# A change to a kernel

A Trainium2 kernel in raw Bass. Each change is traced through the code before it is run; then its result is given, and at the end why.

## The inputs

From the reference program:

~~~python
kernel_name = 'mk_xattn_ffn_d2_seqx_r8_3b5448'
~~~

The reference program's inputs, by name, type and shape:

~~~text
x: float32 [4, 256, 512]
ctx_4096: float32 [4, 1601, 512]
L0_xattn_Wq_d: float32 [512, 64]
L0_xattn_W_qk: float32 [64, 512]
L0_xattn_Wkv_d: float32 [512, 32]
L0_xattn_Wv_u: float32 [32, 512]
L0_ffn_weight_q: int32 [512, 512]
L0_ffn_scale: float32 [512, 4]
L0_ffn_zero_point: float32 [512, 4]
L0_ffn_bias: float32 [512]
L1_xattn_Wq: float32 [1536, 512]
L1_xattn_Wk: float32 [384, 512]
L1_xattn_Wv: float32 [384, 512]
L1_xattn_Wo: float32 [512, 1536]
L1_ffn_W: float32 [512, 512]
L1_ffn_b: float32 [512]
L1_ffn_A: float32 [512, 32]
L1_ffn_Bmat: float32 [32, 512]
L1_ffn_LiMEs: float32 [8, 32]
~~~

## The kernel

This version passes the check below. Parts that the changes do not touch are left out, as marked.

~~~python
from contextlib import ExitStack
import concourse.bass as bass
from concourse import mybir
F32 = mybir.dt.float32
F32R = mybir.dt.float32r
I32 = mybir.dt.int32
ALU = mybir.AluOpType
ACT = mybir.ActivationFunctionType
AX = mybir.AxisListType.X
ds = bass.ds
P = 128
BANK = 512
B, T, D = 4, 256, 512
NC = 1601
DC = D // P
TT = T // P
# ... lines 17 to 19 left out
H1, KV1, HD1 = 16, 4, 96
# ... lines 21 to 23 left out
GC = G * T
QT = GC // P
R, NE = 32, 8
ONE = 1
# ... lines 28 to 32 left out
class Chain:
    def __init__(self, engine, sem, per, b=0):
        self.engine, self.sem, self.n = engine, sem, 0
        self.base = b * per + ONE if per else 0
    def mark(self, ins):
        self.n += 1
        ins.then_inc(self.sem, 1)
# ... lines 40 to 46 stand in the diff
    chain.mark(dve.tensor_scalar(v[:, 0:1], mv[:, 0, 1:2], EPS, None, ALU.add))
    chain.link(dve.bn_aggr(mv[:, 1, :], st[:, 1, :]))
    chain.link(dve.tensor_scalar(v[:, 1:2], mv[:, 1, 1:2], EPS, None, ALU.add))
# ... lines 50 to 55 stand in the diff
    last = None
    for i in range(TT):
        last = dve.tensor_scalar(out[:, i, :], x[:, i, :], mv[:, i, 0:1], y[:, i:i + 1], ALU.subtract, ALU.mult)
        if i < TT - 1:
            chain.link(last)
    return last
LN_STEPS = 6 + 2 + 9 + TT - 1
def build(nc, A, out):
    q_scr = nc.dram_tensor("q_scr", (B, NG, 2, HD1, GC), F32, kind="Internal").ap()
    x_scr = nc.dram_tensor("x_scr", (B, P, TT * D), F32, kind="Internal").ap()
    lt_scr = nc.dram_tensor("lt_scr", (B, P, DC * T), F32, kind="Internal").ap()
    y_scr = nc.dram_tensor("y_scr", (B, P, TT * D), F32, kind="Internal").ap()
    z_scr = nc.dram_tensor("z_scr", (B, R, T), F32, kind="Internal").ap()
    with ExitStack() as ctx:
        ident = ctx.enter_context(nc.sbuf_tensor("ident", [P, P], F32))
        ps = ctx.enter_context(nc.psum_tensor("ps", [P, 8 * BANK], F32))
        ln = {n: ctx.enter_context(nc.sbuf_tensor(f"ln_{n}", s, F32)) for n, s in
              (("st", [P, TT, 6]), ("mv", [P, TT, 2]), ("v", [P, TT]), ("t", [P, TT]), ("u", [P, TT]), ("y", [P, TT]))}
        wo_scr = nc.dram_tensor("wo_turned", (H1 // G, HD1, G * D), F32, kind="Internal").ap()
        latent_attention_and_ffn(nc, A, ident, ps, ln, q_scr, x_scr, lt_scr)
        wkvh = ctx.enter_context(nc.sbuf_tensor("wkvh", [P, DC, 2 * KV1 * HD1], F32R))
        wkvl = ctx.enter_context(nc.sbuf_tensor("wkvl", [P, DC, 2 * KV1 * HD1], F32R))
        w1T = ctx.enter_context(nc.sbuf_tensor("w1T", [P, DC, D], F32))
        h8all = ctx.enter_context(nc.sbuf_tensor("h8all", [P, B, NE], F32))
        dlall = ctx.enter_context(nc.sbuf_tensor("dlall", [P, B, NE], F32))
        turn_weights(nc, A, ident, ps, wkvh, wkvl, wo_scr, w1T)
        grouped_attention(nc, A, ident, ps, ln, q_scr, x_scr, lt_scr, y_scr, z_scr,
                          wkvh, wkvl, wo_scr, w1T, h8all, dlall)
        mixture(nc, A, ident, ps, y_scr, z_scr, h8all, dlall, out)
def latent_attention_and_ffn(nc, A, ident, ps, ln, q_scr, x_scr, lt_scr):
    NP = 4
    rows = [BANK, BANK, BANK, NC - 3 * BANK]
    KT = -(-NC // P)
# ... lines 89 to 95 left out
    with ExitStack() as ctx:
        def sb(name, shape, dt=F32):
            return ctx.enter_context(nc.sbuf_tensor(name, shape, dt))
        def sem(name):
            return ctx.enter_context(nc.semaphore(name))
        in_loop = []
        def counted(name):
            in_loop.append(sem(name))
            return in_loop[-1]
        wqn = sb("wqn", [P, H1 * HD1 // P, D])
        w0i = sb("w0i", [P, DC, D], I32)
        w0n = sb("w0n", [P, DC, D])
        w0s = sb("w0s", [P, DC, D // P])
        w0z = sb("w0z", [P, DC, D // P])
        bias0 = sb("bias0", [P, D])
# ... lines 111 to 114 left out
        w0T = sb("w0T", [P, DC, D])
        wqT = sb("wqT", [P, DC, H1 * HD1])
        xa = sb("xa", [P, TT, D])
        xah = sb("xah", [P, TT, D])
        xaT = sb("xaT", [P, DC, T])
        x = sb("x", [P, TT, D])
        xh = sb("xh", [P, TT, D])
# ... lines 122 to 139 left out
        xa_in, x_in = counted("xa_in"), counted("x_in")
# ... lines 141 to 145 left out
        xh_done, xT_tp, xT_a, xT_d = counted("xh_ready"), counted("x_turned"), counted("xT_by_act"), counted("xT_by_dve")
# ... lines 147 to 158 left out
        def bank(i, n=BANK):
            return ps[:, i * BANK:i * BANK + n]
# ... lines 161 to 169 left out
        def _(sp):
            sp.dma_start(w0i[:, :, :], A["L0_ffn_weight_q"].rearrange("(a p) i -> p a i", p=P)).then_inc(w_0, 16)
            sp.dma_start(w0s[:, :, :], A["L0_ffn_scale"].rearrange("(a p) i -> p a i", p=P)).then_inc(w_0, 16)
            sp.dma_start(w0z[:, :, :], A["L0_ffn_zero_point"].rearrange("(a p) i -> p a i", p=P)).then_inc(w_0, 16)
            sp.dma_start(wqn[:, :, :], A["L1_xattn_Wq"].rearrange("(a p) i -> p a i", p=P)).then_inc(w_q, 16)
# ... lines 175 to 177 left out
            sp.dma_start(wqd[:, :, :], A["L0_xattn_Wq_d"].rearrange("(c p) n -> p c n", p=P)).then_inc(w_small, 16)
            for r in range(3):
                sp.dma_start(wqk[:, :, r * HD0:(r + 1) * HD0],
                             A["L0_xattn_W_qk"].rearrange("l (h e) -> l h e", e=HD0)).then_inc(w_small, 16)
                sp.dma_start(wkv[:, :, r * HD0:(r + 1) * HD0],
                             A["L0_xattn_Wkv_d"].rearrange("(c p) n -> p c n", p=P)).then_inc(w_small, 16)
# ... lines 184 to 188 left out
            with sp.Fori(0, B) as b:
                for p in range(NP):
                    sp.wait_ge(ctx_tp, ONE + b * 16 + 4 * max(p - 1, 0))
                    r0 = p * BANK
                    if rows[p] == BANK:
                        src = A["ctx_4096"][ds(b, 1), r0:r0 + BANK, :].rearrange("o (a p) d -> p (o a) d", p=P)
                        sp.dma_start(cnat[:, p % 2, :, :], src).then_inc(ctx_in[p % 2], 16)
                    else:
                        src = A["ctx_4096"][ds(b, 1), r0:r0 + rows[p], :].rearrange("o p d -> p (o d)")
                        sp.dma_start(cnat[0:rows[p], p % 2, 0, :], src).then_inc(ctx_in[p % 2], 16)
                    if p in (0, 3):
                        sp.wait_ge(*((xah_done, ONE + b) if p == 0 else (x1_st, ONE + b * 32)))
                        sp.dma_start((xa if p == 0 else x)[:, :, :],
                                     A["x"][ds(b, 1), :, :].rearrange("o (t p) d -> p (o t) d", p=P))\
                            .then_inc(xa_in if p == 0 else x_in, 16)
# ... lines 204 to 207 left out
        def _(pool):
# ... lines 209 to 222 left out
        def _(pe):
            pe.wait_ge(const, 9)
            pe.wait_ge(w_deq, 1)
            for n in range(4 + 12):
# ... lines 227 to 230 left out
                for c in range(DC):
                    src = w0n[:, n, c * P:(c + 1) * P] if n < 4 else wqn[:, n - 4, c * P:(c + 1) * P]
                    tp = pe.transpose(ps[:, (n % 2) * BANK + c * P:(n % 2) * BANK + (c + 1) * P], src, ident[:, :])
                tp.then_inc(w_tp, 1)
            pe.wait_ge(w_ev, 16)
            pe.wait_ge(w_small, 16 * 12)
            def turn_ctx(e, p):
# ... lines 238 to 242 left out
                for c in range(DC):
                    for t in range(-(-rows[p] // P)):
                        m = min(P, rows[p] - t * P)
                        tp = pe.transpose(ps[:, c * BANK + t * P:c * BANK + t * P + m],
                                          cnat[0:m, p % 2, t, c * P:(c + 1) * P], ident[0:m, 0:m])
                    tp.then_inc(ctx_tp, 1)
# ... lines 249 to 258 left out
            def turn_c(e, p):
# ... lines 260 to 265 left out
                for t in range(-(-rows[p] // P)):
                    m = min(P, rows[p] - t * P)
                    tp = pe.matmul(bank(M2)[0:m, t * HD0:(t + 1) * HD0], cf[:, t * P:t * P + m],
                                   ident[0:HD0, 0:HD0], start=True, stop=True)
                tp.then_inc(cnat_tp, 1)
            def turn_rows(src, turned):
                for half in range(2):
                    for c in range(2):
                        for t in range(TT):
                            tp = pe.transpose(bank(M0 + half)[:, c * T + t * P:c * T + (t + 1) * P],
                                              src[:, t, (2 * half + c) * P:(2 * half + c + 1) * P], ident[:, :])
                    tp.then_inc(turned, 1)
# ... lines 278 to 281 left out
            def turn_x(e, k, more):
                pe.wait_ge(xh_done, ONE + e * 2 + k + 1)
# ... lines 284 to 459 left out
        def _(act):
            for n in range(0, 16, 2):
# ... lines 462 to 465 left out
                act.copy(dst, bank(0).rearrange("p (c m) -> p c m", c=DC)).then_inc(w_ev, 1)
            def turned_ctx(e, p):
                for c in (0, 2):
                    act.wait_ge(ctx_tp, ONE + e * 16 + 4 * p + c + 1)
                    act.wait_ge(c_mm, ONE + e * 4 + p)
                    act.copy(cT[:, c, 0:rows[p]], bank(c, rows[p])).then_inc(ctxT_a, 1)
            def copy_c(e, p):
# ... lines 473 to 475 left out
                act.copy(cf[:, 0:rows[p]], bank(OB)[0:HD0, 0:rows[p]]).then_inc(cf_done, 1)
            def turned_xa(e):
                act.wait_ge(xaT_tp, ONE + e * 2 + 1)
                act.wait_ge(cq_mm, ONE + e)
                act.copy(xaT[:, 0:2, :], bank(M0).rearrange("p (c m) -> p c m", c=2)).then_inc(xaT_a, 1)
            def turned_x(e, k):
# ... lines 482 to 486 left out
                act.copy(xT[:, 0:2, :], bank(M0).rearrange("p (c m) -> p c m", c=2)).then_inc(xT_a, 1)
            def copy_queries(e, hp):
                act.wait_ge(a_mm, ONE + e * 8 + hp + 1)
                act.copy(ast[0:HD1, hp * BANK:(hp + 1) * BANK], bank(M0 + hp % 2)[0:HD1, :]).then_inc(ahi, 1)
            def rows_of(e, g):
                for half in range(2):
                    act.wait_ge(row_mm, ONE + e * 8 + 2 * g + half + 1)
                    act.mul(ast[HD1:HD1 + 1, g * GC + half * BANK:g * GC + (half + 1) * BANK],
                            bank(M0 + half)[HD1:HD1 + 1, :], -1.0).then_inc(row_done, 1)
# ... lines 496 to 502 left out
            def attend(e):
                for g in range(NG):
# ... lines 505 to 515 left out
                    act.copy(osb[:, :], bank(OB)).then_inc(o_done, 1)
            def between(e, f):
# ... lines 518 to 523 left out
                if f is not None:
# ... lines 525 to 528 left out
                    act.copy(cq[:, :], bank(M2)[0:LQ, 0:T]).then_inc(cq_done, 1)
# ... lines 530 to 539 left out
                if e is not None:
                    for hp in range(8):
                        act.wait_ge(q_mm, ONE + e * 8 + hp + 1)
                        act.wait_ge(q_st[hp % 2], ONE + e * 128 + 32 * (hp // 2))
                        act.copy(qst[:, hp % 2, 0, :], bank(M0 + hp % 2)[0:HD1, :]).then_inc(qhi, 1)
# ... lines 545 to 564 left out
        def _(dve):
# ... lines 566 to 578 left out
            def turned_ctx(e, p):
                for c in (1, 3):
                    dve.wait_ge(ctx_tp, ONE + e * 16 + 4 * p + c + 1)
                    dve.wait_ge(c_mm, ONE + e * 4 + p)
                    dve.tensor_copy(cT[:, c, 0:rows[p]], bank(c, rows[p])).then_inc(ctxT_d, 1)
            def split_c(e, p):
                lo = cst[HD0:2 * HD0, p * BANK:p * BANK + rows[p]]
                dve.wait_ge(cf_done, ONE + e * 4 + p + 1)
                dve.tensor_tensor(lo, bank(OB)[HD0:2 * HD0, 0:rows[p]], lo, ALU.subtract).then_inc(cst_done, 1)
# ... lines 588 to 598 left out
            def normalise(chain, e, k):
                dve.wait_ge(xT_tp, ONE + e * 4 + 2 * k)
                layernorm(dve, chain, xh, x, ln["st"], ln["mv"], ln["v"], ln["t"], ln["u"], ln["y"])\
                    .then_inc(xh_done, 1)
# ... lines 603 to 613 left out
            def split_queries(e, hp):
                lo = ast[2 * HD0:3 * HD0, hp * BANK:(hp + 1) * BANK]
                dve.wait_ge(ahi, ONE + e * 8 + hp + 1)
                dve.tensor_tensor(lo, bank(M0 + hp % 2)[2 * HD0:3 * HD0, :], lo, ALU.subtract).then_inc(alo, 1)
# ... lines 618 to 628 left out
            def attended(chain, e, g):
                dve.wait_ge(bd_mm, ONE + e * NG + g + 1)
                if g == 0:
                    dve.wait_ge(x_in, ONE + e * 16 + 16)
# ... lines 633 to 663 left out
            def between(chain, e, f):
# ... lines 665 to 702 left out
                for hp in range(8):
# ... lines 704 to 706 left out
                    if e is not None:
                        dve.wait_ge(qhi, ONE + e * 8 + hp + 1)
                        dve.tensor_tensor(qst[:, hp % 2, 1, :], bank(M0 + hp % 2)[0:HD1, :], qst[:, hp % 2, 0, :],
                                          ALU.subtract).then_inc(qlo, 1)
# ... lines 711 to 722 left out
def turn_weights(nc, A, ident, ps, wkvh, wkvl, wo_scr, w1T):
    with ExitStack() as ctx:
        def sem(name):
            return ctx.enter_context(nc.semaphore(name))
        W = KV1 * HD1
        wk = ctx.enter_context(nc.sbuf_tensor("wk_rows", [P, 2, W // P, D], F32))
        wo = ctx.enter_context(nc.sbuf_tensor("wo_rows", [P, DC, H1 * HD1], F32))
        w1 = ctx.enter_context(nc.sbuf_tensor("w1_rows", [P, DC, D], F32))
        woT = ctx.enter_context(nc.sbuf_tensor("woT_all", [HD1, H1, D], F32))
        kv_in, w1_in, wo_in = sem("kv_rows_in"), sem("w1_rows_in"), sem("wo_rows_in")
        tp, hi, done, wo_st = sem("rows_turned"), sem("rows_hi"), sem("rows_copied"), sem("wo_stored")
        NKV = 2 * W // P
        block = ctx.enter_context(nc.Block())
        def bank(i):
            return ps[:, i * BANK:(i + 1) * BANK]
        N = NKV + DC + H1
        @block.sync
        def _(sp):
            for i, name in enumerate(("L1_xattn_Wk", "L1_xattn_Wv")):
                sp.dma_start(wk[:, i, :, :], A[name].rearrange("(a p) i -> p a i", p=P)).then_inc(kv_in, 16)
            sp.dma_start(w1[:, :, :], A["L1_ffn_W"].rearrange("(a p) i -> p a i", p=P)).then_inc(w1_in, 16)
            sp.dma_start(wo[:, :, :], A["L1_xattn_Wo"].rearrange("(a p) i -> p a i", p=P)).then_inc(wo_in, 16)
# ... lines 745 to 750 left out
        def _(pe):
            for n in range(N):
# ... lines 753 to 757 left out
                for c in range(DC):
                    if n < NKV:
                        src = wk[:, n // 3, n % 3, c * P:(c + 1) * P]
                    elif n < NKV + DC:
                        src = w1[:, n - NKV, c * P:(c + 1) * P]
                    else:
                        h = n - NKV - DC
                        src = wo[:, c, h * HD1:(h + 1) * HD1]
                    m = pe.transpose(bank(n % 2)[0:src.shape[1], c * P:(c + 1) * P], src, ident[:, :])
                m.then_inc(tp, 1)
        @block.scalar
        def _(act):
            for n in range(N):
                act.wait_ge(tp, n + 1)
                src = bank(n % 2).rearrange("p (c m) -> p c m", c=DC)
                if n < NKV:
                    act.copy(wkvh[:, :, n * P:(n + 1) * P], src).then_inc(hi, 1)
                elif n % 2:
                    act.wait_ge(done, n)
                    dst = w1T[:, :, (n - NKV) * P:(n - NKV + 1) * P] if n < NKV + DC else woT[:, n - NKV - DC, :]
                    if n >= NKV + DC:
                        src = bank(n % 2)[0:HD1, :]
                    act.copy(dst, src).then_inc(done, 1)
        @block.vector
        def _(dve):
            for n in range(N):
                src = bank(n % 2).rearrange("p (c m) -> p c m", c=DC)
                if n < NKV:
                    dve.wait_ge(hi, n + 1)
                    dve.tensor_tensor(wkvl[:, :, n * P:(n + 1) * P], src, wkvh[:, :, n * P:(n + 1) * P], ALU.subtract)\
                        .then_inc(done, 1)
                elif n % 2 == 0:
                    dve.wait_ge(tp, n + 1)
                    dve.wait_ge(done, n)
                    dst = w1T[:, :, (n - NKV) * P:(n - NKV + 1) * P] if n < NKV + DC else woT[:, n - NKV - DC, :]
                    if n >= NKV + DC:
                        src = bank(n % 2)[0:HD1, :]
                    dve.tensor_copy(dst, src).then_inc(done, 1)
def grouped_attention(nc, A, ident, ps, ln, q_scr, x_scr, lt_scr, y_scr, z_scr, wkvh, wkvl, wo_scr, w1T, h8all,
# ... lines 797 to 802 stand in the diff
    keys = [P] * (KT - 1) + [NK - (KT - 1) * P]
    cuts = widths(NK, 4)
    NI = QT * len(cuts)
    RING = (KV1 - 1) * NI + KV1 * (1 + TT * G)
    XW = rows[-1] + 1
    with ExitStack() as ctx:
        def sb(name, shape, dt=F32):
            return ctx.enter_context(nc.sbuf_tensor(name, shape, dt))
        def sem(name):
            return ctx.enter_context(nc.semaphore(name))
        in_loop = []
        def counted(name):
            in_loop.append(sem(name))
            return in_loop[-1]
        kh = sb("kh", [HD1 + 1, KV1, NK + 1], F32R)
        kl = sb("kl", [HD1, KV1, NK + 1], F32R)
        vh = sb("vh", [P, KT, KV1, HD1 + 1], F32R)
        vl = sb("vl", [P, KT, KV1, HD1 + 1], F32R)
# ... lines 821 to 827 stand in the diff
        o = sb("o1", [P, GC])
        rec = sb("rec1", [P, G * TT])
        pm = sb("pm1", [P, QT, NP])
        mx = sb("mx1", [P, QT])
        aw = sb("aw", [P, DC, R])
        liT = sb("liT", [R, NE])
        bias8 = sb("bias8", [P, NE])
        zb = sb("zb", [R, T])
        one = sb("one", [HD1 + 1, 2])
        w_small, const = sem("w_small1"), sem("const1")
        wo_in = counted("wo_in")
        x_in, piece_in = counted("x1_in"), counted("piece_in")
        q_in = [counted("q_in0"), counted("q_in1")]
        tp, xh_done, xl_done = counted("piece_turned"), counted("piece_hi"), counted("piece_lo")
        k_mm, khi, klo, v_mm, vhi, v_done = counted("k_product"), counted("k_hi"), counted("k_lo"), counted("v_product"), counted("v_hi"), counted("v_lo")
        mx_mm, mx_done = counted("first_max_scores1"), counted("first_max_part1")
        ring_mm, ring_done, mxr_done = counted("ring_product"), counted("ring_read"), counted("max_ready1")
        row_mm, row_done = counted("max_turned1"), counted("max_row1")
        s_mm, phi, exp_done = counted("scores1"), counted("probs_hi"), counted("probs1")
        plo_d, plo_p = counted("probs_lo_by_dve"), counted("probs_lo_by_pool")
        av_mm, o_done = counted("values1"), counted("o_copied1")
        n_done, xT_tp, xT_a, xT_d = counted("x_normal"), counted("x_turned1"), counted("xT1_by_act"), counted("xT1_by_dve")
        z_mm, z_done, h8_mm, h8_done = counted("z_product"), counted("z_copied"), counted("h8_product"), counted("h8_kept")
        dl_mm, dl_done, h_mm, h_done = counted("dl_product"), counted("dl_kept"), counted("h_product"), counted("h_added")
        y_st, z_st = counted("y_stored"), counted("z_stored")
        step = counted("dve_step1")
        block = ctx.enter_context(nc.Block())
# ... lines 855 to 861 stand in the diff
        ph, pl = parts[:, 0, :, 0:GC], parts[:, 1, :, 0:GC]
        pf = xT[:, :, :].rearrange("p (h c) m -> p h (c m)", h=2)
        def beside(kv):
            maxima = [("max", kv + 1, i) for i in range(NI)] if kv + 1 < KV1 else []
            if kv < 1:
                return maxima
            order, maxima = maxima[:6] + [("sum", kv - 1, 0)], maxima[6:]
            for i in range(TT * G):
                order += maxima[:2] + [("out", kv - 1, i)]
                maxima = maxima[2:]
            return order + maxima
        ring = {}
        for kv in range(KV1 + 1):
            for item in beside(kv):
                ring[item] = len(ring)
        assert len(ring) == RING
        @block.sync
        def _(sp):
            sp.dma_start(aw[:, :, :], A["L1_ffn_A"].rearrange("(c p) r -> p c r", p=P)).then_inc(w_small, 16)
            with nc.allow_non_contiguous_dma(reason="256 values"):
                sp.dma_start(liT[:, :], A["L1_ffn_LiMEs"].rearrange("e r -> r e")).then_inc(w_small, 16)
            sp.dma_start(bias8[:, :], A["L1_ffn_b"][0:NE].rearrange("(a n) -> a n", a=1).to_broadcast([P, NE]))\
                .then_inc(w_small, 16)
            with sp.Fori(0, B) as b:
                def load_q(kv):
                    for part, q in ((0, qh[0:HD1, kv % 2, :]), (1, ql[:, kv % 2, :])):
                        sp.dma_start(q.bitcast(F32), q_scr[ds(b, 1), kv, part, :, :].rearrange("o p n -> p (o n)"))\
                            .then_inc(q_in[kv % 2], 16)
                def load_wo(kv):
# ... lines 891 to 911 stand in the diff
                        load_q(1)
                    if p == 3:
                        load_wo(0)
                sp.wait_ge(y_st, ONE + b * 16)
                sp.dma_start(x[:, :, :].rearrange("p a b -> p (a b)"),
                             x_scr[ds(b, 1), :, :].rearrange("o p n -> p (o n)")).then_inc(x_in, 16)
# ... lines 918 to 925 left out
        def _(pool):
# ... lines 927 to 934 left out
            with pool.Fori(0, B) as b:
                for n in range(KV1 * KT):
                    m = keys[n % KT]
                    pool.wait_ge(exp_done, ONE + b * KV1 * KT * 2 + 2 * n + 2)
                    pool.tensor_tensor(pl[0:m, n % 2, BANK:GC], pf[0:m, 1, :],
                                       ph[0:m, n % 2, BANK:GC].bitcast(F32), ALU.subtract).then_inc(plo_p, 1)
        @block.tensor
        def _(pe):
            pe.wait_ge(w_small, 48)
# ... lines 944 to 957 stand in the diff
                n = 0
                for l, r in ((0, 0), (1, 0), (0, 1)):
                    for c in range(DC):
# ... lines 961 to 965 left out
            def keys_of(e, p, kv):
                if kv == 0:
                    pe.wait_ge(xl_done, ONE + e * NP + p + 1)
                n, i = rows[p] + rows[p] % 2, p * KV1 + kv
                if i >= 2:
                    pe.wait_ge(klo, ONE + e * NP * KV1 + i - 1)
                else:
                    pe.wait_ge(o_done, ONE + e * KV1 * 2)
                three(bank(OB + i % 2)[0:HD1, 0:n],
                      lambda l, c: (wkvh, wkvl)[l][:, c, kv * HD1:(kv + 1) * HD1],
                      lambda r, c: (xh, xl)[r][:, p % 2, c, 0:n], lambda: None).then_inc(k_mm, 1)
            def first_max(e, p, j):
                n = p * QT + j
                if j == 0:
                    pe.wait_ge(khi, ONE + e * NP * KV1 + p * KV1 + 1)
                    if p == 0:
                        pe.wait_ge(q_in[0], ONE + e * 64 + 32)
                    if p + 1 < NP:
                        pe.wait_ge(xl_done, ONE + e * NP + p + 2)
                if n >= 4:
                    pe.wait_ge(mx_done, ONE + e * NP * QT + n - 3)
                k = rows[p] + rows[p] % 2
                pe.matmul(bank(j % 4)[:, 0:k], qh[0:HD1, 0, j * P:(j + 1) * P], kh[0:HD1, 0, p * T:p * T + k],
                          start=True, stop=True).then_inc(mx_mm, 1)
            def values_of(e, p):
                items = iter(range(QT))
                def fill():
                    j = next(items, None)
                    if j is not None:
                        first_max(e, p, j)
                for t in range(-(-rows[p] // P)):
                    i, m = 2 * p + t, min(P, rows[p] - t * P)
# ... lines 998 to 1008 left out
                    three(bank(M0 + i % 2)[0:m, 0:W],
                          lambda l, c: (xh, xl)[l][:, p % 2, c, t * P:t * P + m],
                          lambda r, c: (wkvh, wkvl)[r][:, c, W:2 * W], fill).then_inc(v_mm, 1)
                for _ in range(QT):
                    fill()
            def ring_item(e, kind, kv, i):
                n = ring[kind, kv, i]
                at = bank(M0 + n % 2)
                if n >= 2:
                    pe.wait_ge(ring_done, ONE + e * RING + n - 1)
                if kind == "max":
                    if i == 0:
                        pe.wait_ge(q_in[kv % 2], ONE + e * 64 + 32 * (kv // 2 + 1))
                    if i < 2:
                        pe.wait_ge(row_done, ONE + e * 2 * KV1 + 2 * kv)
                    j, (k0, _, k) = i // len(cuts), cuts[i % len(cuts)]
                    mm = pe.matmul(at[:, 0:k], qh[0:HD1, kv % 2, j * P:(j + 1) * P],
                                   kh[0:HD1, kv, k0:k0 + k], start=True, stop=True)
                elif kind == "sum":
                    pe.wait_ge(row_done, ONE + e * 2 * KV1 + 2 * min(kv + 2, KV1))
                    pe.wait_ge(o_done, ONE + e * 2 * KV1 + 2 * kv + 2)
                    for j in range(QT):
                        mm = pe.matmul(at[:, j:j + 1], o[HD1:HD1 + 1, j * P:(j + 1) * P], one[HD1:HD1 + 1, 0:1],
                                       start=True, stop=True)
                else:
                    if i == 0:
                        pe.wait_ge(wo_in, ONE + e * 16 * KV1 + 16 * (kv + 1))
                    h, t = i // TT, i % TT
                    mm = pe.matmul(at, o[0:HD1, h * T + t * P:h * T + (t + 1) * P], woT[:, h, :],
                                   start=True, stop=True)
                mm.then_inc(ring_mm, 1)
# ... lines 1040 to 1079 left out
            def attend(e):
                pe.wait_ge(klo, ONE + (e + 1) * NP * KV1)
                pe.wait_ge(mx_done, ONE + (e + 1) * NP * QT)
                for kv in range(KV1):
                    items = iter(beside(kv))
                    def fill():
                        item = next(items, None)
                        if item:
                            ring_item(e, *item)
# ... lines 1089 to 1099 left out
            def turn_x(e, f):
# ... lines 1101 to 1103 left out
                for half in range(2):
                    for c in range(2):
                        for t in range(TT):
                            mm = pe.transpose(bank(M0 + half)[:, c * T + t * P:c * T + (t + 1) * P],
                                              xn[:, t, (2 * half + c) * P:(2 * half + c + 1) * P], ident[:, :])
                    mm.then_inc(xT_tp, 1)
            def forward(e, f, step):
# ... lines 1111 to 1120 left out
                if step == 1:
                    pe.wait_ge(h_done, ONE + e * TT + TT)
                    for c in range(DC):
                        mm = pe.matmul(bank(M0)[0:R, 0:T], aw[:, c, :], xT[:, c, :],
                                       start=(c == 0), stop=(c == DC - 1))
                    mm.then_inc(z_mm, 1)
                    for c in range(DC):
                        mm = pe.matmul(bank(M0 + 1)[:, 0:NE], xT[:, c, 1:T:2], w1T[:, c, 0:NE],
                                       start=(c == 0), stop=(c == DC - 1))
                    mm.then_inc(h8_mm, 1)
                if step == 2:
# ... lines 1132 to 1149 stand in the diff
                        values_of(f, p)
                    if p == 1 and e is not None:
                        turn_x(e, f)
                if f is not None:
# ... lines 1154 to 1157 left out
                between(b, b + 1)
            attend(B - 1)
            between(B - 1, None)
        def turned(n):
# ... lines 1162 to 1175 stand in the diff
                act.copy(kh[0:HD1, kv, c0:c0 + n], bank(OB + i % 2)[0:HD1, 0:n]).then_inc(khi, 1)
            def copy_values(e, p):
                for t in range(-(-rows[p] // P)):
                    i, m = 2 * p + t, min(P, rows[p] - t * P)
                    act.wait_ge(v_mm, ONE + e * KT + i + 1)
                    act.copy(vh[0:m, i, :, 0:HD1], bank(M0 + i % 2)[0:m, 0:W].rearrange("p (k e) -> p k e", e=HD1))\
                        .then_inc(vhi, 1)
            def rows_of(e, kv):
                for half in range(2):
                    act.wait_ge(row_mm, ONE + e * 2 * KV1 + 2 * kv + half + 1)
                    act.mul(qh[HD1:HD1 + 1, kv % 2, half * BANK:(half + 1) * BANK],
                            bank(M0 + half)[HD1:HD1 + 1, :], -1.0).then_inc(row_done, 1)
            def attend(e):
                act.wait_ge(v_mm, ONE + (e + 1) * KT)
                act.wait_ge(h_mm, ONE + e * TT)
                act.wait_ge(h8_mm, ONE + e)
                act.wait_ge(xT_tp, ONE + e * 2)
# ... lines 1193 to 1200 stand in the diff
                            cols = slice(half * BANK, (half + 1) * BANK)
                            act.wait_ge(s_mm, ONE + e * KV1 * KT * 2 + 2 * n + half + 1)
                            act.activation(ph[0:keys[kt], n % 2, cols], src, ACT.Exp, scale=S1).then_inc(phi, 1)
# ... lines 1204 to 1209 stand in the diff
                    for half in range(2):
                        act.copy(o[0:HD1 + 1, half * BANK:(half + 1) * BANK], bank(OB + half)[0:HD1 + 1, :])\
                            .then_inc(o_done, 1)
            def forward(e, step):
                if step == 1:
                    act.wait_ge(z_mm, ONE + e + 1)
                    act.wait_ge(z_st, ONE + e * 16)
                    act.copy(zb[:, :], bank(M0)[0:R, 0:T]).then_inc(z_done, 1)
                    act.wait_ge(z_done, ONE + e + 1)
                    act.dma_start(z_scr[ds(e, 1), :, :].rearrange("o p n -> p (o n)"), zb[:, :]).then_inc(z_st, 16)
                    act.wait_ge(h_done, ONE + e * TT + TT)
                    act.dma_start(y_scr[ds(e, 1), :, :].rearrange("o p n -> p (o n)"),
# ... lines 1222 to 1233 stand in the diff
                    if f is not None:
                        copy_values(f, p)
                    if p == 1 and e is not None:
                        act.wait_ge(xT_tp, ONE + e * 2 + 1)
                        act.copy(xT[:, 0:2, :], bank(M0).rearrange("p (c m) -> p c m", c=2)).then_inc(xT_a, 1)
                if f is not None:
                    rows_of(f, 0)
            between(None, 0)
            with act.Fori(0, B - 1) as b:
                attend(b)
                between(b, b + 1)
            attend(B - 1)
# ... lines 1246 to 1258 stand in the diff
                dve.wait_ge(khi, ONE + e * NP * KV1 + i + 1)
                dve.tensor_tensor(kl[:, kv, c0:c0 + n], bank(OB + i % 2)[0:HD1, 0:n], kh[0:HD1, kv, c0:c0 + n],
                                  ALU.subtract).then_inc(klo, 1)
            def values_lo(e, p, t):
                i, m = 2 * p + t, min(P, rows[p] - t * P)
                hi, lo = (a[0:m, i, :, 0:HD1] for a in (vh, vl))
                dve.wait_ge(vhi, ONE + e * KT + i + 1)
                dve.tensor_tensor(lo, bank(M0 + i % 2)[0:m, 0:W].rearrange("p (k e) -> p k e", e=HD1), hi,
                                  ALU.subtract).then_inc(v_done, 1)
            def first_max(e, p):
                for j in range(QT):
# ... lines 1270 to 1273 left out
                    dve.wait_ge(mx_mm, ONE + e * NP * QT + p * QT + j + 1)
                    dve.reduce_max(pm[:, j, p:p + 1], bank(j % 4)[:, 0:rows[p]], AX).then_inc(mx_done, 1)
                for t in range(1, -(-rows[p] // P)):
                    values_lo(e, p, t)
            def max_all(e, kv):
                if kv == 0:
                    dve.wait_ge(mx_done, ONE + (e + 1) * NP * QT)
# ... lines 1281 to 1283 left out
                dve.reduce_max(mx[:, :], pm[:, :, 0:(NP if kv == 0 else len(cuts))], AX).then_inc(mxr_done, 1)
            def ring_item(e, kind, kv, i):
                n = ring[kind, kv, i]
                at = bank(M0 + n % 2)
                if kind == "max" and i == 0:
                    dve.wait_ge(mxr_done, ONE + e * KV1 + kv)
                if kind == "sum" and kv:
                    dve.wait_ge(ring_done, ONE + e * RING + ring["out", kv - 1, TT * G - 1] + 1)
                if kind == "sum" and not kv:
                    dve.wait_ge(ring_done, ONE + e * RING)
                if kind == "out":
                    before = ring["out", kv, i - TT] if i >= TT else ring["sum", kv, 0]
                    dve.wait_ge(ring_done, ONE + e * RING + before + 1)
                    if kv == 0 and i == 0:
                        dve.wait_ge(x_in, ONE + e * 16 + 16)
                dve.wait_ge(ring_mm, ONE + e * RING + n + 1)
                if kind == "max":
                    j, ch = i // len(cuts), i % len(cuts)
                    ins = dve.reduce_max(pm[:, j, ch:ch + 1], at[:, 0:cuts[ch][1]], AX)
                elif kind == "sum":
                    ins = dve.reciprocal(rec[:, :], at[:, 0:QT])
                else:
                    h, t = i // TT, i % TT
                    ins = dve.scalar_tensor_tensor(x[:, t, :], at, rec[:, i:i + 1], x[:, t, :], ALU.mult, ALU.add)
                ins.then_inc(ring_done, 1)
            def attend(e):
                for kv in range(KV1):
                    items = iter(beside(kv))
                    def fill(n):
                        for _ in range(n):
                            item = next(items, None)
                            if item:
                                ring_item(e, *item)
                    for kt in range(KT):
# ... lines 1318 to 1322 left out
                        dve.tensor_tensor(pl[0:m, n % 2, 0:BANK], pf[0:m, 0, :],
                                          ph[0:m, n % 2, 0:BANK].bitcast(F32), ALU.subtract).then_inc(plo_d, 1)
                        if kt + 1 < KT:
                            fill(1)
                        if not late:
# ... lines 1328 to 1336 stand in the diff
                    for t in range(TT):
                        dve.wait_ge(h_mm, ONE + e * TT + t + 1)
                        dve.tensor_tensor(x[:, t, :], bank(M0 + t), x[:, t, :], ALU.add).then_inc(h_done, 1)
                if step == 1:
                    dve.wait_ge(h8_mm, ONE + e + 1)
                    dve.tensor_tensor(h8all[:, ds(e, 1), :].rearrange("p o e -> p (o e)"), bank(M0 + 1)[:, 0:NE],
                                      bias8[:, :], ALU.add).then_inc(h8_done, 1)
                if step == 2:
                    dve.wait_ge(dl_mm, ONE + e + 1)
# ... lines 1346 to 1367 stand in the diff
                        first_max(f, p)
                    if p == 1 and e is not None:
                        dve.wait_ge(xT_tp, ONE + e * 2 + 2)
# ... lines 1371 to 1379 left out
def mixture(nc, A, ident, ps, y_scr, z_scr, h8all, dlall, out):
    NA = B * NE
    with ExitStack() as ctx:
        def sb(name, shape, dt=F32):
            return ctx.enter_context(nc.sbuf_tensor(name, shape, dt))
        def sem(name):
            return ctx.enter_context(nc.semaphore(name))
        y = sb("y", [P, B, TT, D])
        z = sb("z", [R, B, T])
        zp = sb("zp", [R + 1, B, T])
        li = sb("li", [NE, R])
        bm = sb("bm", [R + 1, D])
# ... lines 1392 to 1409 left out
        def bank(i, n=BANK):
            return ps[:, i * BANK:i * BANK + n]
        @block.sync
        def _(sp):
            sp.dma_start(bm[0:R, :], A["L1_ffn_Bmat"]).then_inc(w_in, 16)
            sp.dma_start(bm[R:R + 1, :], A["L1_ffn_b"].rearrange("(a n) -> a n", a=1)).then_inc(w_in, 16)
            sp.dma_start(li[:, :], A["L1_ffn_LiMEs"]).then_inc(w_in, 16)
# ... lines 1417 to 1424 left out
        def _(pool):
# ... lines 1426 to 1428 left out
        def _(pe):
# ... lines 1430 to 1449 left out
        def _(act):
# ... lines 1451 to 1455 left out
        def _(dve):
# ... lines 1457 to 1475 left out
            dve.tensor_tensor(lg[:, :, :], lg[:, :, :], over(r4[:, :]), ALU.subtract).then_inc(a_in, 1)
# ... lines 1477 to 1525 left out
~~~

## The check

Each version is built for the chip and then run in the instruction-level simulator with its race detector on. The run must end, and the outputs must be finite and agree with the reference within bounds. A version can fail by a data race, a semaphore race, a deadlock, NaN or inf, wrong values, a read of memory that it has not written, or a refusal by the build. The simulator fills memory that was never written with NaN and refuses most reads of bytes that still belong to an earlier tile.

## Change 1, to the kernel above

~~~diff
--- before.py
+++ after.py
@@ -40,7 +40,7 @@
     def link(self, ins):
         self.mark(ins)
         self.engine.wait_ge(self.sem, self.base + self.n)
-def layernorm(dve, chain, out, x, st, mv, v, t, u, y):
+def layernorm(dve, chain, out, x, st, mv, v, t, u, y, pause=lambda: None):
     chain.link(dve.bn_stats(st[:, 0, :], x[:, 0, :]))
     chain.mark(dve.bn_stats(st[:, 1, :], x[:, 1, :]))
     chain.link(dve.bn_aggr(mv[:, 0, :], st[:, 0, :]))
@@ -50,6 +50,7 @@
     chain.link(dve.tensor_scalar(t[:, :].bitcast(I32), v[:, :].bitcast(I32), 1, None, ALU.logical_shift_right))
     chain.link(dve.tensor_scalar(y[:, :].bitcast(I32), t[:, :].bitcast(I32), -1.0, RSQRT_GUESS, ALU.mult, ALU.add))
     for _ in range(3):
+        pause()
         chain.link(dve.tensor_tensor(t[:, :], y[:, :], y[:, :], ALU.mult))
         chain.link(dve.scalar_tensor_tensor(u[:, :], t[:, :], -0.5, v[:, :], ALU.mult, ALU.mult))
         chain.link(dve.scalar_tensor_tensor(y[:, :], u[:, :], 1.5, y[:, :], ALU.add, ALU.mult))
@@ -797,6 +798,7 @@
                       dlall):
     W = KV1 * HD1
     NP = 7
+    LAT = 5
     rows = [T] * 6 + [NC - 5 * T]
     NK = T + NC
     KT = -(-NK // P)
@@ -821,7 +823,7 @@
         qh = sb("qh", [HD1 + 1, 2, GC], F32R)
         ql = sb("ql", [HD1, 2, GC], F32R)
         woT = sb("woT", [HD1, G, D])
-        nat = sb("nat", [P, 3, D])
+        nat = sb("nat", [P, 2, 3, D])
         parts = sb("parts", [P, 2, 2, DC * XW], F32R)
         xT = sb("xT1", [P, DC, T])
         x = sb("x1", [P, TT, D])
@@ -855,7 +857,7 @@
         OB, M0 = 4, 6
         def bank(i, n=BANK):
             return ps[:, i * BANK:i * BANK + n]
-        lt = nat[:, :, :].rearrange("p a d -> p (a d)")[:, 0:DC * T].rearrange("p (c m) -> p c m", c=DC)
+        lt = nat[:, LAT % 2, :, :].rearrange("p a d -> p (a d)")[:, 0:DC * T].rearrange("p (c m) -> p c m", c=DC)
         xn = o[:, :].rearrange("p (t d) -> p t d", t=TT)
         xh = parts[:, 0, :, :].rearrange("p i (c m) -> p i c m", c=DC)
         xl = parts[:, 1, :, :].rearrange("p i (c m) -> p i c m", c=DC)
@@ -891,21 +893,24 @@
                     used = ring["out", kv - 1, TT * G - 1] + 1 if kv else 0
                     sp.wait_ge(ring_mm, ONE + b * RING + used)
                     sp.dma_start(woT[:, :, :].rearrange("p h d -> p (h d)"), wo_scr[kv]).then_inc(wo_in, 16)
-                sp.wait_ge(tp, ONE + b * 4 * (NP - 1))
-                sp.dma_start(lt, lt_scr[ds(b, 1), :, :].rearrange("o p (c m) -> p (o c) m", c=DC))\
-                    .then_inc(piece_in, 16)
-                for p in range(1, NP):
-                    if p == 1:
-                        sp.wait_ge(xl_done, ONE + b * NP + 1)
+                for p in range(NP):
+                    if p == LAT + 2:
+                        sp.wait_ge(xl_done, ONE + b * NP + LAT + 1)
                     else:
-                        sp.wait_ge(tp, ONE + b * 4 * (NP - 1) + 4 * (p - 1))
-                    r0 = (p - 1) * T
+                        sp.wait_ge(tp, ONE + b * 4 * (NP - 1) + 4 * max(p - 1, 0))
+                    if p == LAT % 2:
+                        sp.wait_ge(xl_done, ONE + b * NP)
                     n2 = 2 * P
-                    src = A["ctx_4096"][ds(b, 1), r0:r0 + n2, :].rearrange("o (a p) d -> p (o a) d", p=P)
-                    sp.dma_start(nat[:, 0:2, :], src).then_inc(piece_in, 16)
-                    if rows[p] > n2:
-                        src = A["ctx_4096"][ds(b, 1), r0 + n2:r0 + rows[p], :].rearrange("o p d -> p (o d)")
-                        sp.dma_start(nat[0:rows[p] - n2, 2, :], src).then_inc(piece_in, 16)
+                    if p == LAT:
+                        sp.dma_start(lt, lt_scr[ds(b, 1), :, :].rearrange("o p (c m) -> p (o c) m", c=DC))\
+                            .then_inc(piece_in, 16)
+                    else:
+                        r0 = (p if p < LAT else p - 1) * T
+                        src = A["ctx_4096"][ds(b, 1), r0:r0 + n2, :].rearrange("o (a p) d -> p (o a) d", p=P)
+                        sp.dma_start(nat[:, p % 2, 0:2, :], src).then_inc(piece_in, 16)
+                        if rows[p] > n2:
+                            src = A["ctx_4096"][ds(b, 1), r0 + n2:r0 + rows[p], :].rearrange("o p d -> p (o d)")
+                            sp.dma_start(nat[0:rows[p] - n2, p % 2, 2, :], src).then_inc(piece_in, 16)
                     if p == 1:
                         sp.wait_ge(s_mm, ONE + b * KV1 * KT * 2)
                         load_q(0)
@@ -944,14 +949,16 @@
             pe.wait_ge(const, 5)
             def turn(e, p):
                 pe.wait_ge(piece_in, ONE + e * 16 * (NP + 1) + 16 * (p + 1) + (16 if rows[p] > T else 0))
-                if p == 1:
+                if p == 0:
                     pe.wait_ge(exp_done, ONE + e * KV1 * KT * 2)
+                elif p == 1:
+                    pe.wait_ge(xl_done, ONE + e * NP + 1)
                 else:
                     pe.wait_ge(mx_done, ONE + e * NP * QT + (p - 1) * QT)
                 for c in range(DC):
                     for t in range(-(-rows[p] // P)):
                         m = min(P, rows[p] - t * P)
-                        mm = pe.transpose(bank(c)[:, t * P:t * P + m], nat[0:m, t, c * P:(c + 1) * P],
+                        mm = pe.transpose(bank(c)[:, t * P:t * P + m], nat[0:m, p % 2, t, c * P:(c + 1) * P],
                                           ident[0:m, 0:m])
                     mm.then_inc(tp, 1)
             def three(out, lhs, rhs, fill):
@@ -1132,18 +1139,24 @@
                     pe.wait_ge(z_done, ONE + e + 1)
                     pe.matmul(bank(M0)[:, 0:NE], zb[:, 1:T:2], liT[:, :], start=True, stop=True).then_inc(dl_mm, 1)
             def between(e, f):
+                outs = iter(beside(KV1) if e is not None else [])
+                def out(n):
+                    for _ in range(n):
+                        item = next(outs, None)
+                        if item:
+                            ring_item(e, *item)
                 for p in range(NP):
-                    if f is not None and p + 1 < NP:
-                        turn(f, p + 1)
-                    if p == 0 and e is not None:
-                        outs = iter(beside(KV1))
-                        ring_item(e, *next(outs))
+                    if p == 0:
+                        if f is not None:
+                            turn(f, 0)
+                        out(4)
                     for kv in range(KV1):
                         if f is not None:
+                            if kv == (2 if p == 0 else 0) and p + 1 < NP and p + 1 != LAT:
+                                turn(f, p + 1)
                             keys_of(f, p, kv)
-                        if p == 0 and e is not None:
-                            ring_item(e, *next(outs))
-                            ring_item(e, *next(outs))
+                        if p == 0:
+                            out(1 if kv < KV1 - 1 else 2)
                         if kv == 1 and e is not None and 2 <= p < 5:
                             forward(e, f, p - 2)
                     if f is not None:
@@ -1162,14 +1175,13 @@
             return ps[:, 0:DC * BANK].rearrange("p (c m) -> p c m", c=DC)[:, :, 0:n]
         @block.scalar
         def _(act):
-            def latents_hi(e):
-                act.wait_ge(piece_in, ONE + e * 16 * (NP + 1) + 16)
-                act.wait_ge(v_mm, ONE + e * KT)
-                act.copy(xh[:, 0, :, 0:rows[0]], lt).then_inc(xh_done, 1)
             def piece_hi(e, p):
-                act.wait_ge(tp, ONE + e * 4 * (NP - 1) + 4 * p)
                 act.wait_ge(v_mm, ONE + e * KT + 2 * max(p - 1, 0))
-                act.copy(xh[:, p % 2, :, 0:rows[p]], turned(rows[p])).then_inc(xh_done, 1)
+                if p == LAT:
+                    act.wait_ge(piece_in, ONE + e * 16 * (NP + 1) + 16 * (p + 1))
+                else:
+                    act.wait_ge(tp, ONE + e * 4 * (NP - 1) + 4 * (p + 1 if p < LAT else p))
+                act.copy(xh[:, p % 2, :, 0:rows[p]], lt if p == LAT else turned(rows[p])).then_inc(xh_done, 1)
             def keys_hi(e, p, kv):
                 i, n, c0 = p * KV1 + kv, rows[p] + rows[p] % 2, p * T
                 act.wait_ge(k_mm, ONE + e * NP * KV1 + i + 1)
@@ -1193,8 +1205,6 @@
                 for kv in range(KV1):
                     for kt in range(KT):
                         n = kv * KT + kt
-                        if kt == KT - 1 and kv + 1 < KV1:
-                            rows_of(e, kv + 1)
                         act.wait_ge(av_mm, ONE + e * KV1 * KT + max(n - 1, 0))
                         for half in range(2):
                             src = bank((n % 2) * 2 + half)[0:keys[kt], :]
@@ -1204,6 +1214,8 @@
                             act.wait_ge((plo_d, plo_p)[half], ONE + e * KV1 * KT + n)
                             act.activation(pf[0:keys[kt], half, :], src, ACT.Exp, scale=S1)\
                                 .then_inc(exp_done, 1)
+                    if kv + 1 < KV1:
+                        rows_of(e, kv + 1)
                     act.wait_ge(av_mm, ONE + e * KV1 * KT + (kv + 1) * KT)
                     if kv:
                         act.wait_ge(ring_mm, ONE + e * RING + ring["out", kv - 1, TT * G - 1] + 1)
@@ -1222,12 +1234,12 @@
                                   x[:, :, :].rearrange("p a b -> p (a b)")).then_inc(y_st, 16)
             def between(e, f):
                 if f is not None:
-                    latents_hi(f)
+                    piece_hi(f, 0)
                 for p in range(NP):
-                    if f is not None and p + 1 < NP:
-                        piece_hi(f, p + 1)
                     for kv in range(KV1):
                         if f is not None:
+                            if kv == (2 if p == 0 else 0) and p + 1 < NP:
+                                piece_hi(f, p + 1)
                             keys_hi(f, p, kv)
                         if kv == 1 and e is not None and 2 <= p < 5:
                             forward(e, p - 2)
@@ -1246,13 +1258,10 @@
             between(B - 1, None)
         @block.vector
         def _(dve):
-            def latents_lo(e):
-                dve.wait_ge(xh_done, ONE + e * NP + 1)
-                dve.tensor_tensor(xl[:, 0, :, 0:rows[0]], lt, xh[:, 0, :, 0:rows[0]].bitcast(F32), ALU.subtract)\
-                    .then_inc(xl_done, 1)
             def piece_lo(e, p):
                 dve.wait_ge(xh_done, ONE + e * NP + p + 1)
-                dve.tensor_tensor(xl[:, p % 2, :, 0:rows[p]], turned(rows[p]), xh[:, p % 2, :, 0:rows[p]],
+                whole, hi = (lt if p == LAT else turned(rows[p])), xh[:, p % 2, :, 0:rows[p]]
+                dve.tensor_tensor(xl[:, p % 2, :, 0:rows[p]], whole, hi.bitcast(F32) if p == LAT else hi,
                                   ALU.subtract).then_inc(xl_done, 1)
             def keys_lo(e, p, kv):
                 i, n, c0 = p * KV1 + kv, rows[p] + rows[p] % 2, p * T
@@ -1328,9 +1337,9 @@
                             fill(2)
                         if kv + 1 < KV1 and kt == KT - 3:
                             max_all(e, kv + 1)
-            def normalise(chain, e):
+            def normalise(chain, e, pause):
                 dve.wait_ge(ring_done, ONE + (e + 1) * RING)
-                layernorm(dve, chain, xn, x, ln["st"], ln["mv"], ln["v"], ln["t"], ln["u"], ln["y"])\
+                layernorm(dve, chain, xn, x, ln["st"], ln["mv"], ln["v"], ln["t"], ln["u"], ln["y"], pause)\
                     .then_inc(n_done, 1)
             def forward(e, step):
                 if step == 0:
@@ -1346,22 +1355,31 @@
                     dve.tensor_copy(dlall[:, ds(e, 1), :].rearrange("p o e -> p (o e)"), bank(M0)[:, 0:NE])\
                         .then_inc(dl_done, 1)
             def between(chain, e, f):
-                if f is not None:
-                    latents_lo(f)
+                outs = iter(beside(KV1) if e is not None else [])
+                def out(n):
+                    for _ in range(n):
+                        item = next(outs, None)
+                        if item:
+                            ring_item(e, *item)
+                if f is not None:
+                    piece_lo(f, 0)
+                out(4)
                 for p in range(NP):
-                    if p == 0 and e is not None:
-                        outs = iter(beside(KV1))
-                        ring_item(e, *next(outs))
+                    kvs = iter(range(KV1))
+                    def next_keys():
+                        kv = next(kvs, None)
+                        if kv is not None and f is not None:
+                            if kv == 2 and p == 0:
+                                piece_lo(f, 1)
+                            keys_lo(f, p, kv)
+                            if kv == 0 and 0 < p < NP - 1:
+                                piece_lo(f, p + 1)
                     for kv in range(KV1):
-                        if f is not None:
-                            keys_lo(f, p, kv)
-                            if kv == 0 and p + 1 < NP:
-                                piece_lo(f, p + 1)
-                        if p == 0 and e is not None:
-                            ring_item(e, *next(outs))
-                            ring_item(e, *next(outs))
+                        next_keys()
+                        if p == 0:
+                            out(1 if kv < KV1 - 1 else 2)
                         if kv == 0 and p == 1 and e is not None:
-                            normalise(chain, e)
+                            normalise(chain, e, next_keys)
                         if kv == 1 and e is not None and 2 <= p < 5:
                             forward(e, p - 2)
                     if f is not None:
~~~

### Trace

1. The diff, hunk by hunk.
- `layernorm` gains `pause`, called three times in the Newton loop.
- `LAT = 5` names the latent piece.
- `nat` grows from `[P, 3, D]` to `[P, 2, 3, D]`; `lt` becomes a view of slot `LAT % 2` = 1.
- The SP load loop covers p = 0..6, with new waits on `tp` and `xl_done`. All loads still increment `piece_in`.
- PE `turn` gets new waits for p = 0 and 1, and reads slot `p % 2`.
- PE `between` moves the turns and the ring items.
- ACT `latents_hi` is folded into `piece_hi`, and `rows_of` moves behind the kt loop.
- DVE `latents_lo` is folded into `piece_lo`, `normalise` takes a pause, and `between` is reordered.

2. Shapes. `rows` = six of 256 and 1601 − 1280 = 321. Context pieces 0..4 take r0 = 0, 256, 512, 768, 1024. Piece 5 is the latents. Piece 6 has r0 = 5·256 = 1280 and loads 256 + 65 rows into slot 0, reaching 1601. Keys and values share the index p (`c0 = p * T`, `i = 2 * p + t`), so their order is permuted consistently. `lt` needs 4·256 = 1024 floats of the slot's 1536. The added space is 3·512·4 = 6144 bytes per partition.

3. Reuse of the `nat` slots in batch b. p=0 waits `tp` 24b: every earlier turn is done, including piece 6 in slot 0. p=1 waits `tp` 24b and, by `if p == LAT % 2`, `xl_done` 7b: the earlier `lt` has been read by DVE, which itself waited for ACT's `xh_done`. p=2 waits +4 (piece 0 turned), p=3 +8 (piece 1), p=4 +12 (piece 2), p=5 +16 (piece 3, slot 1), p=6 +20 (piece 4, slot 0). The branch `p == LAT + 2` is 7 and never taken; the next occupant of slot 1 is the next batch's p=1, closed above. The bytes are not overwritten early.

4. Does the count on `piece_in` still tell which load has landed? The old code loaded latents, then waited `xl_done` before p=1, and waited for each piece's turn before the next load. The only overlapping pair was piece 6's two parts, awaited together. Now, for b=0: p=0 waits `tp` ≥ 1, met at the start, and issues `.then_inc(piece_in, 16)`. p=1 waits `tp` ≥ ONE + 4·max(0, 0) = 1 and `xl_done` ≥ 1, both at their base value, and issues another `.then_inc(piece_in, 16)`. Nothing between them waits for piece 0 to land. Both are in flight on the same semaphore.

5. The consumer is `pe.wait_ge(piece_in, ONE + 0 + 16 * (0 + 1))`, 17. The sixteen units can be a mixture, for example 12 from piece 0 and 4 from piece 1. The Trainium skill's DMA page states that when two DMAs in flight share one semaphore, an intermediate threshold can pass before the first has fully landed, and that each in-flight slot needs its own. It also says completion is not FIFO per issuing engine, so the common SP queue does not close this. `turn(0, 0)` may therefore transpose rows of slot 0 still being written.

6. Does another wait in front of `turn` close it? For p=0 the other one is `exp_done`, ONE at b=0, which says nothing about the load. For p=1 the threshold is 33. Piece 2's load waits `tp` 4, hence for piece 0, but piece 1 need not have landed, so units of piece 2 can count toward 33. In the middle, piece 4 is issued at `tp` 12 while piece 3 may be in flight; the wait for 64 has the same fault. For p=5 ACT waits 96, while piece 6's two loads are issued at `tp` 20 with no wait on piece 5, so they can fill the count. p=6 waits for 128, the whole batch, which is sound. Elsewhere in the kernel overlapping streams use two semaphores: `ctx_in[p % 2]` and `q_in[kv % 2]`. Here the declaration stays `counted("piece_in")`, one semaphore.

7. Do the three engines agree on order, or is there a cycle? PE at p=0: turn 0, `out(4)`, keys 0, keys 1, turn 1, keys 2. ACT: `piece_hi` 0, keys 0, 1, `piece_hi` 1, keys 2. DVE: `piece_lo` 0, `out(4)`, keys 0, 1, `piece_lo` 1, keys 2. At p=1, PE and ACT handle piece 2 ahead of key 0 and DVE directly after it; besides `piece_in`, `turn(2)` waits only `mx_done` 8, met by `first_max(0)`. `turn(1)` waits `xl_done` 1, so banks 0..3 have been read. At p=5 `turn(6)` waits `mx_done` 40, the maxima of pieces 0..4. No cycle shows.

8. Turn counts: ACT waits 4(p+1) for p<5, that is 4..20, and 24 for p=6. That matches six turned pieces. `xh` slot reuse waits `v_mm` 2(p−1), which covers the values of piece p−2.

9. Ring items: `beside(4)` has one sum and eight outs, 9 items. `out` takes 4 + 1 + 1 + 1 + 2 = 9 on both PE and DVE, so all are consumed.

10. The pause: at p=1, `next_keys()` does key 0, then three pauses do keys 1..3, and later calls find the iterator empty. The chain waits that follow a link are already issued before the pause, and keys do not alter the chain's count. `normalise` waits for the whole ring before `xn` overwrites `o`.

11. `rows_of` now follows the last tile's exps. The ring's "max" and "sum" items wait on `row_done`. PE's score loop is left out, so its exact place relative to the row cannot be followed; ACT's last exps wait only `av_mm` n−1, and no cycle shows in the printed lines.

12. Weighing: reuse, counts and engine orders close. What remains is the shared `piece_in`, open from the first batch's first wait: the wait at 17 can be met by increments of two unordered DMAs. The related data race on `nat` follows from that same wait, and values might even come out right in one schedule. The forecast is that the race detector objects to the semaphore first.

Verdict before the run: it fails with a semaphore race (chance of passing: 7 in 100).

### Result

The version failed with a semaphore race.

~~~text
SemaphoreRace: PE (I-5802) waits for semaphore $164 piece_in >= 17, which can be met by SP (I-5351) (incremented it to 17) and also by SP (I-5362) (incremented it to 33): on hardware the wait may pass after either.
~~~

## Trying a fix

Steps 4 and 5 found it: PE's `piece_in >= 17` is the wait in `turn(0, 0)`, and SP's increments to 17 and 33 belong to the loads of pieces 0 and 1. Step 6's later thresholds share the slip, including ACT's latent wait. Each `nat` slot needs its own completion semaphore and count.

~~~diff
--- before.py
+++ after.py
@@ -839,5 +839,6 @@
         w_small, const = sem("w_small1"), sem("const1")
         wo_in = counted("wo_in")
-        x_in, piece_in = counted("x1_in"), counted("piece_in")
+        x_in = counted("x1_in")
+        piece_in = [counted("piece_in0"), counted("piece_in1")]
         q_in = [counted("q_in0"), counted("q_in1")]
         tp, xh_done, xl_done = counted("piece_turned"), counted("piece_hi"), counted("piece_lo")
@@ -859,4 +860,7 @@
             return ps[:, i * BANK:i * BANK + n]
         lt = nat[:, LAT % 2, :, :].rearrange("p a d -> p (a d)")[:, 0:DC * T].rearrange("p (c m) -> p c m", c=DC)
+        def landed(e, p):
+            per = 16 * (NP // 2) if p % 2 else 16 * ((NP + 1) // 2 + 1)
+            return piece_in[p % 2], ONE + e * per + 16 * (p // 2 + 1) + (16 if rows[p] > T else 0)
         xn = o[:, :].rearrange("p (t d) -> p t d", t=TT)
         xh = parts[:, 0, :, :].rearrange("p i (c m) -> p i c m", c=DC)
@@ -904,12 +908,12 @@
                     if p == LAT:
                         sp.dma_start(lt, lt_scr[ds(b, 1), :, :].rearrange("o p (c m) -> p (o c) m", c=DC))\
-                            .then_inc(piece_in, 16)
+                            .then_inc(piece_in[p % 2], 16)
                     else:
                         r0 = (p if p < LAT else p - 1) * T
                         src = A["ctx_4096"][ds(b, 1), r0:r0 + n2, :].rearrange("o (a p) d -> p (o a) d", p=P)
-                        sp.dma_start(nat[:, p % 2, 0:2, :], src).then_inc(piece_in, 16)
+                        sp.dma_start(nat[:, p % 2, 0:2, :], src).then_inc(piece_in[p % 2], 16)
                         if rows[p] > n2:
                             src = A["ctx_4096"][ds(b, 1), r0 + n2:r0 + rows[p], :].rearrange("o p d -> p (o d)")
-                            sp.dma_start(nat[0:rows[p] - n2, p % 2, 2, :], src).then_inc(piece_in, 16)
+                            sp.dma_start(nat[0:rows[p] - n2, p % 2, 2, :], src).then_inc(piece_in[p % 2], 16)
                     if p == 1:
                         sp.wait_ge(s_mm, ONE + b * KV1 * KT * 2)
@@ -949,5 +953,5 @@
             pe.wait_ge(const, 5)
             def turn(e, p):
-                pe.wait_ge(piece_in, ONE + e * 16 * (NP + 1) + 16 * (p + 1) + (16 if rows[p] > T else 0))
+                pe.wait_ge(*landed(e, p))
                 if p == 0:
                     pe.wait_ge(exp_done, ONE + e * KV1 * KT * 2)
@@ -1179,5 +1183,5 @@
                 act.wait_ge(v_mm, ONE + e * KT + 2 * max(p - 1, 0))
                 if p == LAT:
-                    act.wait_ge(piece_in, ONE + e * 16 * (NP + 1) + 16 * (p + 1))
+                    act.wait_ge(*landed(e, p))
                 else:
                     act.wait_ge(tp, ONE + e * 4 * (NP - 1) + 4 * (p + 1 if p < LAT else p))
~~~

Slot 0 gains 80 per batch and slot 1 gains 48. Each next load in a slot waits for the turn, or for `xl_done` after the latents, hence after the counted load; piece 6's two parts are awaited together. The new risks are one more semaphore and a left-out use of `piece_in`. A second fault in the reordered ring or row work could still show, but the printed orders close, so a pass is likelier. Chance of passing: 80 in 100.

The patched version passed the check.

The run confirms the patch under the checker; it was not run on a chip. The two semaphores cure the fault and add no wait, so piece 1's load can still be issued before piece 0's has landed and no overlap is given up. "Step 6's later thresholds share the slip" is too wide: the last one, for p=6, counts the whole batch and was sound. No other printed place needs mending.

## Why change 1 failed

The rule is in the Trainium skill's DMA page: with two DMAs in flight on one semaphore, the later one's early engine completions can fill the count. A chip is therefore exposed too, since PE could transpose rows of piece 0 that have not landed. Before the change, each load waited for the `xl_done` or `tp` that followed the previous piece's use, so only the last piece's two parts overlapped.

The trace in hindsight. The forecast was right, and steps 4 and 5 decided it by the cause the message gives. Step 6 has three false values: "the wait for 64", "ACT waits 96" and "p=6 waits for 128" leave out `ONE`; `turn` waits for 65 and 129, and ACT for 97. Its reasoning holds with the right values. The thresholds on `tp`, `xl_done`, `mx_done` and `v_mm` in steps 3, 6, 7 and 8 are likewise given without `ONE`, which changes no conclusion. Step 11 says that ACT's last exps wait only for `av_mm`; they also wait for `s_mm`, and those into `pf` for `plo_d` or `plo_p`. The patched version settles for the checker the doubts on slot reuse, engine order and the moved `rows_of`, which step 11 left open because PE's score loop is not printed. The message names only the first wait, so the failing run does not test the later waits of step 6; the patch covers them too. The data race on `nat` in step 12 is likely but was not reported, and the checker reports none in the patched version.

To carry over. When one buffer filled by DMA becomes two slots so that a load can run ahead, check for each threshold on the load semaphore whether a load that it does not count can be issued before the awaited ones have landed. If it can, give the slots separate semaphores, and let each load into a slot wait for the use of that slot's previous load. Holding the later load back until the awaited ones have landed would also be sound, but it gives up the overlap.
